# FFN edge sort inside the joint GNN-and-sort stage: the low-digit one-hot goes from the Vector engine to the Scalar engine, and three tiles per block instead of two are placed by matmul

A Trainium2 kernel in raw Bass, reviewed for correctness before it was run.

## The reference

~~~python
import numpy as np
import jax
import jax.numpy as jnp
def _softmax(x, axis=-1):
    return jax.nn.softmax(x, axis=axis)
def _gelu(x):
    return jax.nn.gelu(x, approximate=True)
def _silu(x):
    return jax.nn.silu(x)
def _sigmoid(x):
    return jax.nn.sigmoid(x)
def _layernorm(x, axis=-1, eps=1e-05):
    m = jnp.mean(x, axis=axis, keepdims=True)
    v = jnp.var(x, axis=axis, keepdims=True)
    return (x - m) / jnp.sqrt(v + eps)
def _scatter_add(tgt, idx, src, axis=0):
    return tgt.at[idx].add(src)
def _segment_sum(src, seg, n):
    return jax.ops.segment_sum(src, seg, n)
kernel_name = 'mk_gps_d1_gnn_r8_913955'
def setup_inputs(seed: int=0):
    np.random.seed(seed)
    _w = jnp.asarray
    def _rec_inputs():
        import jax
        import jax.numpy as jnp
        _gk = jax.random.key(seed)
        x = -0.0003713 + 1 * jax.random.normal(jax.random.fold_in(_gk, 1), (6250, 256), jnp.float32)
        src = jax.random.randint(jax.random.fold_in(_gk, 2), (100000,), 0, 6250, jnp.int32)
        dst = jax.random.randint(jax.random.fold_in(_gk, 3), (100000,), 0, 6250, jnp.int32)
        _o = jnp.argsort(dst, stable=True)
        src = src[_o]
        dst = dst[_o]
        return (x, src, dst)
    x, src, dst = _rec_inputs()
    def _L0_gnn_setup():
        import jax, jax.numpy as jnp
        import numpy as np
        N = 6250
        E = 100000
        DIN = 256
        DOUT = 64
        H = 4
        NEG_SLOPE = 0.01
        key = jax.random.key(seed)
        k0, k1, k2, k3, k4 = jax.random.split(key, 5)
        h = jax.random.normal(k0, (N, DIN), dtype=jnp.float32)
        src = jax.random.randint(k1, (E,), 0, N)
        dst = jax.random.randint(k2, (E,), 0, N)
        W = jax.random.normal(k3, (H, DOUT, DIN), dtype=jnp.float32) * np.float32(np.sqrt(2.0) * np.sqrt(2.0 / (DIN + DOUT)))
        att = jax.random.normal(k4, (H, 2 * DOUT), dtype=jnp.float32) * np.float32(np.sqrt(2.0) * np.sqrt(2.0 / (2 * DOUT + 1)))
        return {'h': h, 'src': src, 'dst': dst, 'W': W, 'att': att}
    _L0_gnn_all = _L0_gnn_setup()
    _L0_gnn_in = {k: v for k, v in _L0_gnn_all.items() if k in ('W', 'att')}
    del _L0_gnn_all
    def _L0_mix_setup():
        import jax, jax.numpy as jnp
        import numpy as np
        HEADS = 8
        DIM_HEAD = 32
        SCALE = DIM_HEAD ** (-0.5)
        EPS = 1e-05
        def _layernorm_gamma(x, gamma):
            mu = jnp.mean(x, axis=-1, keepdims=True)
            var = jnp.var(x, axis=-1, keepdims=True)
            return (x - mu) * jax.lax.rsqrt(var + EPS) * gamma
        key = jax.random.key(seed)
        k1, k2, k3 = jax.random.split(key, 3)
        B, N, D = (8, 2048, 256)
        hidden = HEADS * DIM_HEAD
        x = jax.random.normal(k1, (B, N, D), dtype=jnp.float32)
        Wqkv = jax.random.normal(k2, (D, 3 * hidden), dtype=jnp.float32) * D ** (-0.5)
        Wout = jax.random.normal(k3, (hidden, D), dtype=jnp.float32) * hidden ** (-0.5)
        gamma = jnp.ones((D,), dtype=jnp.float32)
        return {'x': x, 'Wqkv': Wqkv, 'Wout': Wout, 'gamma': gamma}
    _L0_mix_all = _L0_mix_setup()
    _L0_mix_in = {k: v for k, v in _L0_mix_all.items() if k in ('Wqkv', 'Wout', 'gamma')}
    del _L0_mix_all
    def _L0_ffn_setup():
        import jax, jax.numpy as jnp
        import numpy as np
        B, N, D = (16, 512, 256)
        NUM_EXPERTS, TOP_K, HEADS = (4, 2, 4)
        N_EDGES = 131072
        LN_EPS = 1e-05
        def _layernorm(x, g, b):
            mu = x.mean(-1, keepdims=True)
            var = ((x - mu) ** 2).mean(-1, keepdims=True)
            return (x - mu) * jax.lax.rsqrt(var + LN_EPS) * g + b
        def _forward(x, edge_index, W_gat, att_src, att_dst, b_gat, ln_gamma, ln_beta, W1, b1, W2, b2):
            Bc, Nc, Dc = x.shape
            M = Bc * Nc
            x_flat = x.reshape(M, Dc)
            h = (x_flat @ W_gat).reshape(M, HEADS, NUM_EXPERTS)
            loops = jnp.arange(M, dtype=edge_index.dtype)
            src = jnp.concatenate([edge_index[0], loops])
            dst = jnp.concatenate([edge_index[1], loops])
            a_src = (h * att_src).sum(-1)
            a_dst = (h * att_dst).sum(-1)
            e = jax.nn.leaky_relu(a_src[src] + a_dst[dst], negative_slope=0.2)
            e_max = jax.ops.segment_max(e, dst, num_segments=M)
            ee = jnp.exp(e - e_max[dst])
            denom = jax.ops.segment_sum(ee, dst, num_segments=M)
            alpha = ee / (denom[dst] + 1e-16)
            msg = h[src] * alpha[:, :, None]
            agg = jax.ops.segment_sum(msg, dst, num_segments=M).reshape(M, HEADS * NUM_EXPERTS) + b_gat
            scores = _layernorm(agg, ln_gamma, ln_beta).reshape(M, HEADS, NUM_EXPERTS).mean(1)
            scores = scores.reshape(Bc, Nc, NUM_EXPERTS)
            topk_s, topk_i = jax.lax.top_k(scores, TOP_K)
            w = jax.nn.softmax(topk_s, axis=-1)
            out = jnp.zeros_like(x)
            for ei in range(NUM_EXPERTS):
                g = jnp.where(topk_i == ei, w, 0.0).sum(-1)
                hh = jax.nn.gelu(x @ W1[ei] + b1[ei], approximate=False)
                out = out + g[..., None] * (hh @ W2[ei] + b2[ei])
            return out
        key = jax.random.key(seed)
        ks = jax.random.split(key, 8)
        s = 0.05
        return {'x': jax.random.normal(ks[0], (B, N, D), jnp.float32), 'W_gat': jax.random.normal(ks[1], (D, HEADS * NUM_EXPERTS), jnp.float32) * s, 'att_src': jax.random.normal(ks[2], (HEADS, NUM_EXPERTS), jnp.float32) * s, 'att_dst': jax.random.normal(ks[3], (HEADS, NUM_EXPERTS), jnp.float32) * s, 'b_gat': jnp.zeros((HEADS * NUM_EXPERTS,), jnp.float32), 'ln_gamma': jnp.ones((HEADS * NUM_EXPERTS,), jnp.float32), 'ln_beta': jnp.zeros((HEADS * NUM_EXPERTS,), jnp.float32), 'W1': jax.random.normal(ks[4], (NUM_EXPERTS, D, 2 * D), jnp.float32) * s, 'b1': jnp.zeros((NUM_EXPERTS, 2 * D), jnp.float32), 'W2': jax.random.normal(ks[5], (NUM_EXPERTS, 2 * D, D), jnp.float32) * s, 'b2': jnp.zeros((NUM_EXPERTS, D), jnp.float32), 'edge_index': jax.random.randint(ks[6], (2, N_EDGES), 0, B * N, jnp.int32)}
    _L0_ffn_all = _L0_ffn_setup()
    _L0_ffn_in = {k: v for k, v in _L0_ffn_all.items() if k in ('W_gat', 'att_src', 'att_dst', 'b_gat', 'ln_gamma', 'ln_beta', 'W1', 'b1', 'W2', 'b2', 'edge_index')}
    del _L0_ffn_all
    return {'x': x, 'src': src, 'dst': dst, 'L0_gnn_W': _L0_gnn_in['W'], 'L0_gnn_att': _L0_gnn_in['att'], 'L0_mix_Wqkv': _L0_mix_in['Wqkv'], 'L0_mix_Wout': _L0_mix_in['Wout'], 'L0_mix_gamma': _L0_mix_in['gamma'], 'L0_ffn_W_gat': _L0_ffn_in['W_gat'], 'L0_ffn_att_src': _L0_ffn_in['att_src'], 'L0_ffn_att_dst': _L0_ffn_in['att_dst'], 'L0_ffn_b_gat': _L0_ffn_in['b_gat'], 'L0_ffn_ln_gamma': _L0_ffn_in['ln_gamma'], 'L0_ffn_ln_beta': _L0_ffn_in['ln_beta'], 'L0_ffn_W1': _L0_ffn_in['W1'], 'L0_ffn_b1': _L0_ffn_in['b1'], 'L0_ffn_W2': _L0_ffn_in['W2'], 'L0_ffn_b2': _L0_ffn_in['b2'], 'L0_ffn_edge_index': _L0_ffn_in['edge_index']}
def reference(x, src, dst, L0_gnn_W, L0_gnn_att, L0_mix_Wqkv, L0_mix_Wout, L0_mix_gamma, L0_ffn_W_gat, L0_ffn_att_src, L0_ffn_att_dst, L0_ffn_b_gat, L0_ffn_ln_gamma, L0_ffn_ln_beta, L0_ffn_W1, L0_ffn_b1, L0_ffn_W2, L0_ffn_b2, L0_ffn_edge_index):
    import jax
    import jax.numpy as jnp
    def _L0_gnn_ref(h, src, dst, W, att):
        import jax, jax.numpy as jnp
        import numpy as np
        N = 6250
        E = 100000
        DIN = 256
        DOUT = 64
        H = 4
        NEG_SLOPE = 0.01
        z = jnp.einsum('ni,hoi->hno', h, W)
        a_src, a_dst = (att[:, :DOUT], att[:, DOUT:])
        e_src = jnp.einsum('hno,ho->hn', z, a_src)
        e_dst = jnp.einsum('hno,ho->hn', z, a_dst)
        e = e_src[:, src] + e_dst[:, dst]
        e = jnp.where(e > 0, e, NEG_SLOPE * e)
        def per_head(e_h, z_h):
            m = jax.ops.segment_max(e_h, dst, num_segments=N)
            m = jnp.where(jnp.isfinite(m), m, 0.0)
            ex = jnp.exp(e_h - m[dst])
            den = jax.ops.segment_sum(ex, dst, num_segments=N)
            alpha = ex / jnp.maximum(den[dst], jnp.float32(1e-16))
            return jax.ops.segment_sum(alpha[:, None] * z_h[src], dst, num_segments=N)
        out = jax.vmap(per_head)(e, z)
        return jnp.transpose(out, (1, 0, 2)).reshape(N, H * DOUT)
    def _L0_mix_ref(x, Wqkv, Wout, gamma):
        import jax, jax.numpy as jnp
        import numpy as np
        HEADS = 8
        DIM_HEAD = 32
        SCALE = DIM_HEAD ** (-0.5)
        EPS = 1e-05
        def _layernorm_gamma(x, gamma):
            mu = jnp.mean(x, axis=-1, keepdims=True)
            var = jnp.var(x, axis=-1, keepdims=True)
            return (x - mu) * jax.lax.rsqrt(var + EPS) * gamma
        B, N, D = x.shape
        qkv = x @ Wqkv
        q, k, v = jnp.split(qkv, 3, axis=-1)
        def to_heads(t):
            return t.reshape(B, N, HEADS, DIM_HEAD).transpose(0, 2, 1, 3)
        q, k, v = map(to_heads, (q, k, v))
        q = jax.nn.softmax(q, axis=-1) * SCALE
        k = jax.nn.softmax(k, axis=2)
        context = jnp.einsum('bhnd,bhne->bhde', k, v)
        out = jnp.einsum('bhde,bhnd->bhne', context, q)
        out = out.transpose(0, 2, 1, 3).reshape(B, N, HEADS * DIM_HEAD)
        out = out @ Wout
        return _layernorm_gamma(out, gamma)
    def _L0_ffn_ref(x, W_gat, att_src, att_dst, b_gat, ln_gamma, ln_beta, W1, b1, W2, b2, edge_index):
        import jax, jax.numpy as jnp
        import numpy as np
        B, N, D = (16, 512, 256)
        NUM_EXPERTS, TOP_K, HEADS = (4, 2, 4)
        N_EDGES = 131072
        LN_EPS = 1e-05
        def _layernorm(x, g, b):
            mu = x.mean(-1, keepdims=True)
            var = ((x - mu) ** 2).mean(-1, keepdims=True)
            return (x - mu) * jax.lax.rsqrt(var + LN_EPS) * g + b
        def _forward(x, edge_index, W_gat, att_src, att_dst, b_gat, ln_gamma, ln_beta, W1, b1, W2, b2):
            Bc, Nc, Dc = x.shape
            M = Bc * Nc
            x_flat = x.reshape(M, Dc)
            h = (x_flat @ W_gat).reshape(M, HEADS, NUM_EXPERTS)
            loops = jnp.arange(M, dtype=edge_index.dtype)
            src = jnp.concatenate([edge_index[0], loops])
            dst = jnp.concatenate([edge_index[1], loops])
            a_src = (h * att_src).sum(-1)
            a_dst = (h * att_dst).sum(-1)
            e = jax.nn.leaky_relu(a_src[src] + a_dst[dst], negative_slope=0.2)
            e_max = jax.ops.segment_max(e, dst, num_segments=M)
            ee = jnp.exp(e - e_max[dst])
            denom = jax.ops.segment_sum(ee, dst, num_segments=M)
            alpha = ee / (denom[dst] + 1e-16)
            msg = h[src] * alpha[:, :, None]
            agg = jax.ops.segment_sum(msg, dst, num_segments=M).reshape(M, HEADS * NUM_EXPERTS) + b_gat
            scores = _layernorm(agg, ln_gamma, ln_beta).reshape(M, HEADS, NUM_EXPERTS).mean(1)
            scores = scores.reshape(Bc, Nc, NUM_EXPERTS)
            topk_s, topk_i = jax.lax.top_k(scores, TOP_K)
            w = jax.nn.softmax(topk_s, axis=-1)
            out = jnp.zeros_like(x)
            for ei in range(NUM_EXPERTS):
                g = jnp.where(topk_i == ei, w, 0.0).sum(-1)
                hh = jax.nn.gelu(x @ W1[ei] + b1[ei], approximate=False)
                out = out + g[..., None] * (hh @ W2[ei] + b2[ei])
            return out
        return _forward(x, edge_index, W_gat, att_src, att_dst, b_gat, ln_gamma, ln_beta, W1, b1, W2, b2)
    xn = _layernorm(x, axis=-1)
    x = x + _L0_gnn_ref(xn, src, dst, L0_gnn_W, L0_gnn_att) + _L0_mix_ref(xn[None], L0_mix_Wqkv, L0_mix_Wout, L0_mix_gamma)[0]
    x = x + _L0_ffn_ref(_layernorm(x, axis=-1)[None], L0_ffn_W_gat, L0_ffn_att_src, L0_ffn_att_dst, L0_ffn_b_gat, L0_ffn_ln_gamma, L0_ffn_ln_beta, L0_ffn_W1, L0_ffn_b1, L0_ffn_W2, L0_ffn_b2, L0_ffn_edge_index)[0]
    return x
_drawn_inputs = setup_inputs
def setup_inputs(seed=0):
    import zlib
    import numpy as np
    out = dict(_drawn_inputs(seed))
    spreads = {'L0_mix_gamma': (1.0, 0.2),
     'L0_ffn_b_gat': (0.0, 0.1),
     'L0_ffn_ln_gamma': (1.0, 0.2),
     'L0_ffn_ln_beta': (0.0, 0.1),
     'L0_ffn_b1': (0.0, 0.1),
     'L0_ffn_b2': (0.0, 0.1)}
    factors = {}
    for name, (base, spread) in spreads.items():
        noise = np.random.default_rng([zlib.crc32(name.encode()), seed]).standard_normal(out[name].shape)
        drawn = base * np.exp(spread * noise) if base else spread * noise
        out[name] = jnp.asarray(drawn.astype(out[name].dtype))
    for name, factor in factors.items():
        out[name] = (out[name] * factor).astype(out[name].dtype)
    return out
~~~

## The kernel before

This version passed the check below.

Parts that the change does not touch are left out, as marked.

~~~python
from contextlib import ExitStack
import concourse.bass as bass
from concourse import mybir
P = 128
N = 6250
NT = (N + P - 1) // P
NPAD = NT * P
LAST = N - (NT - 1) * P
D = 256
H = 4
EPS = 1e-5
NEG = -1.0e30
NOWHERE = 1 << 20
HIS = 64
MIX_HEADS, MIX_DIM = 8, 32
EXPERTS, HIDDEN = 4, 512
FFN_BLOCK = 7
F32 = mybir.dt.float32
BF16 = mybir.dt.bfloat16
FP16 = mybir.dt.float16
I32 = mybir.dt.int32
ALU = mybir.AluOpType
ACT = mybir.ActivationFunctionType
AX = mybir.AxisListType.X
class Graph:
    def __init__(self, name, edges, width, chunk, cols, slope):
        self.name, self.edges, self.width, self.chunk, self.cols, self.slope = name, edges, width, chunk, cols, slope
        self.per_head = cols // H
        self.chunks = width // chunk
        self.row = cols + H
        self.state = cols + 2 * H
        assert width % chunk == 0 and self.chunks % 2 == 0 and P * width >= edges
GNN = Graph("gnn", 100000, 784, 14, 256, 0.01)
FFN = Graph("ffn", 131072, 1024, 16, 16, 0.2)
SORT_BLOCKS = P
SORT_TILES = FFN.width // P
PUT_TILES = 2
def first(i):
    return isinstance(i, int) and i == 0
def in_pairs(eng, count, step):
    for s in range(2):
        step(s, 0, s)
    with eng.Fori(1, count // 2) as i:
        for s in range(2):
            step(i * 2 + s, i, s)
    if count % 2:
        step(count - 1, count // 2, 0)
def in_two_stages(eng, count, front, back):
    def step(t, i, s):
        front(t, i, s)
        if not first(t):
            back(t - 1, i - 1 if s == 0 else i, 1 - s)
    in_pairs(eng, count, step)
    back(count - 1, (count - 1) // 2, (count - 1) % 2)
def tile_rows(t):
    return LAST if isinstance(t, int) and t == NT - 1 else P
def heads(ap, per_head):
    return ap.unsqueeze(2).to_broadcast([P, H, per_head])
class Kernel:
    def __init__(self, nc, io):
        self.nc, self.io = nc, io
# ... lines 62 to 64 left out
    def sb(self, stack, name, shape, dt=F32):
        return stack.enter_context(self.nc.sbuf_tensor(f"{self.part}_{name}", list(shape), dt))
    def several(self, stack, name, *shapes):
        sizes = [1] * len(shapes)
        for n, shape in enumerate(shapes):
# ... lines 70 to 81 left out
    def ps(self, stack, name, shape, dt=F32):
        return stack.enter_context(self.nc.psum_tensor(f"{self.part}_{name}", list(shape), dt))
    def sem(self, stack, name):
        sem = self.nc.alloc_semaphore(f"{self.part}_{name}")
# ... lines 86 to 93 left out
    def dram(self, name, shape, dt=F32):
        t = self.nc.dram_tensor(name, list(shape), dt, kind="Internal").ap()
        self.scratch[name] = t
        return t
    def setup(self):
        nc, io, keep = self.nc, self.io, self.keep
        self.ident = self.sb(keep, "ident", [P, P])
        self.ones = self.sb(keep, "ones", [P, P])
        self.below = self.sb(keep, "below", [P, P])
        self.ed = {g.name: self.sb(keep, f"ed_{g.name}", [P, NT, H]) for g in (GNN, FFN)}
# ... lines 104 to 116 left out
        self.kmax = self.sb(keep, "kmax", [P, D])
        ident, ones, below = self.ident, self.ones, self.below
        with ExitStack() as here:
            block = here.enter_context(nc.Block())
            @block.gpsimd
            def _(pool):
                pool.memset(ident[:, :], 0.0)
                pool.memset(ones[:, :], 1.0)
                pool.drain()
                pool.affine_select(out=ident[:, :], in_=ident[:, :], compare_op=ALU.not_equal, fill=1.0,
                                   base=0, pattern=[[-1, P]], channel_multiplier=1)
                pool.affine_select(out=below[:, :], in_=ones[:, :], compare_op=ALU.is_gt, fill=0.0,
                                   base=0, pattern=[[1, P]], channel_multiplier=-1)
            @block.vector
            def _(dve):
# ... lines 132 to 135 left out
    def load_x(self, stack):
        nc, x = self.nc, self.io["x"]
        self.X = self.sb(stack, "X", [P, NT, D])
        X = self.X
# ... lines 140 to 151 left out
    def segments(self, g, dst):
        nc = self.nc
        W = g.width
        U = 16
        groups = W // U
        with ExitStack() as here:
# ... lines 158 to 160 left out
            iota_i = self.sb(here, "iota_i", [P, P], I32)
            iota = self.sb(here, "iota", [P, P], BF16)
            oh_lo, oh_hi = self.sb(here, "oh_lo", [P, 2, U, P], BF16), self.sb(here, "oh_hi", [P, 2, U, HIS], BF16)
            (cnt, tot, run, base, nz, end, t1, t2, q1, q2) = self.several(
                here, "nodes_small",
                [P, HIS],
# ... lines 167 to 178 left out
            padded, loaded, iota_made = self.sem(here, "padded"), self.sem(here, "dst_loaded"), self.sem(here, "iota_made")
            hot, counted = self.sem(here, "hot"), self.sem(here, "counted")
            cnt_ready, prefixed = self.sem(here, "cnt_ready"), self.sem(here, "prefixed")
            lo_ready, lo_stored = self.sem(here, "lo_ready"), self.sem(here, "lo_stored")
# ... lines 183 to 204 left out
            def _(pool):
                pool.iota(iota_i[:, :], pattern=[[1, P]], base=0, channel_multiplier=0)
                pool.drain()
                pool.tensor_copy(iota[:, :], iota_i[:, :]).then_inc(iota_made, 1)
            @block.tensor
            def _(pe):
                def step(n, i, s):
                    pe.wait_ge(hot, n + 1)
                    for u in range(U):
                        mm = pe.matmul(hist[:, :], oh_lo[:, s, u, :], oh_hi[:, s, u, :],
# ... lines 215 to 218 left out
                pe.matmul(pre[:, :], self.below[:, :], cnt[:, :], start=True, stop=True)
                pe.matmul(total[:, :], self.ones[:, :], cnt[:, :], start=True, stop=True).then_inc(prefixed, 1)
            @block.vector
            def _(dve):
# ... lines 223 to 234 left out
                def step(n, i, s):
                    if not first(i):
                        dve.wait_ge(counted, n - 1)
                    for out, part, size in ((oh_lo, lo, P), (oh_hi, hi, HIS)):
                        ins = dve.tensor_tensor(out[:, s, :, :], iota[:, 0:size].unsqueeze(1).to_broadcast([P, U, size]),
                                                part[:, bass.ds(n * U, U)].unsqueeze(2).to_broadcast([P, U, size]),
                                                ALU.is_equal)
                    ins.then_inc(hot, 1)
                in_pairs(dve, groups, step)
                dve.wait_ge(counted, groups)
# ... lines 245 to 247 left out
                dve.drain()
                dve.tensor_tensor_scan(run[:, :], self.ones[:, 0:HIS], tot[:, :], 0.0, ALU.mult, ALU.add)
                dve.drain()
                dve.tensor_tensor(run[:, :], run[:, :], tot[:, :], ALU.subtract)
# ... lines 252 to 254 left out
                if g is FFN:
                    dve.tensor_copy(self.base_ffn[:, :], run[:, :])
                dve.tensor_copy(base[:, :], run[:, 0:NT])
                dve.tensor_scalar(nz[:, :], cnt[:, 0:NT], 1.0, None, ALU.min)
                dve.tensor_tensor(end[:, :], run[:, 0:NT], cnt[:, 0:NT], ALU.add)
# ... lines 260 to 278 left out
                def index(out, value, valid):
# ... lines 280 to 285 left out
                    dve.drain()
                row_of(q1, base)
                row_of(q2, end)
                index(self.seg_at[g.name], base, nz)
                index(self.end_at[g.name], end, nz)
                dve.tensor_tensor(q1[:, :], q2[:, :], q1[:, :], ALU.is_gt)
# ... lines 292 to 295 left out
    def norm_stats(self, stack):
# ... lines 297 to 299 left out
        with ExitStack() as here:
            (mv, st, mv7, eps, std) = self.several(
                here, "stat_parts",
                [P, NT, 2],
# ... lines 304 to 325 left out
            def _(act):
                act.wait_ge(stats_done, 1)
                act.activation(std[:, :], mv[:, :, 1], ACT.Sqrt, bias=eps[:, 0:1]).then_inc(root_done, 1)
        return mean, rstd
    def project(self):
        nc, io = self.nc, self.io
        ident, ones = self.ident, self.ones
        kmax = self.kmax
        with ExitStack() as here:
# ... lines 335 to 338 left out
            wqkv = self.sb(here, "wqkv", [P, 2, 3 * D])
            (xn, xt) = self.several(
                here, "turned_rows",
                [P, 2, D],
                [P, 2, 2, P])
            (z_row, qkv, km) = self.several(
                here, "kmax_parts",
                [P, 2, D + 2 * H],
# ... lines 347 to 474 left out
    def mix(self, room):
        nc, io = self.nc, self.io
        ident, ones, kmax = self.ident, self.ones, self.kmax
        SCALE = MIX_DIM ** -0.5
        G = 7
# ... lines 480 to 482 left out
        with ExitStack() as here:
            (loaded, made, wout, gamma, bmask, ctx, rden, cw, qt, mx, sm, st, mv, mv7, std, eps) = self.several(
                here, "mix_parts",
                [P, 2, G * 2 * D],
# ... lines 487 to 540 left out
            def _(pe):
                def context(g, i, s):
                    pe.wait_ge(k_exp, g + 1)
                    for u in range(G):
# ... lines 545 to 547 left out
                        for j in range(2):
                            cols = slice(j * P, (j + 1) * P)
                            pe.matmul(pc[j][:, 0:P], kv(s)[0:rows, u, D + j * P:D + (j + 1) * P], tiles(made, s)[0:rows, u, cols],
                                      start=head, stop=tail, skip_group_check=True)
                            mm = pe.matmul(pd[j][:, 0:1], tiles(made, s)[0:rows, u, cols], ones[0:rows, 0:1],
                                           start=head, stop=tail, skip_group_check=True)
                    mm.then_inc(summed, 1)
# ... lines 555 to 582 left out
            def _(act):
# ... lines 584 to 603 left out
                act.wait_ge(var_ready, 1)
                act.activation(std[:, :], mv[:, :, 1], ACT.Sqrt, bias=eps[:, 0:1]).then_inc(std_ready, 1)
            @block.vector
            def _(dve):
# ... lines 608 to 686 left out
    def sort_columns(self, stack):
        nc, io = self.nc, self.io
        W, T = FFN.width, SORT_TILES
        ident = self.ident
        dst, src = io["L0_ffn_edge_index"][1, :], io["L0_ffn_edge_index"][0, :]
        flat = "p a b -> p (a b)"
        self.dcol, self.src_lo, self.src_hi = self.several(stack, "columns", [P, T, P], [P, T, P], [P, T, P])
        self.lo, self.hi = self.sb(stack, "lo", [P, T, P], BF16), self.sb(stack, "hi", [P, T, P], BF16)
        dcol, src_lo, src_hi, lo, hi = self.dcol, self.src_lo, self.src_hi, self.lo, self.hi
# ... lines 696 to 724 left out
                dve.drain()
                dve.tensor_copy(hif[:, :], di[:, :])
                dve.drain()
                dve.tensor_copy(hi[:, :, :].rearrange(flat), hif[:, :])
                dve.scalar_tensor_tensor(lo[:, :, :].rearrange(flat), hif[:, :], -float(P),
                                         dcol[:, :, :].rearrange(flat), ALU.mult, ALU.add)
                dve.wait_ge(raw_loaded, 32)
                dve.tensor_scalar(rawf[:, :], raw[:, :], float(N - 1), None, ALU.min).then_inc(raw_ready, 1)
                dve.wait_ge(raw_turned, 2)
                dve.tensor_copy(di[:, :], turned)
                dve.tensor_copy(src_lo[:, :, :].rearrange(flat), turned)
                dve.drain()
                dve.tensor_scalar(di[:, :], di[:, :], (HIS - 1) * P, None, ALU.bitwise_and)
                dve.drain()
                dve.tensor_copy(src_hi[:, :, :].rearrange(flat), di[:, :])
                dve.drain()
                dve.tensor_tensor(src_lo[:, :, :].rearrange(flat), src_lo[:, :, :].rearrange(flat),
                                  src_hi[:, :, :].rearrange(flat), ALU.subtract)
    def sort_parts(self, stack):
        nc, io = self.nc, self.io
        W, T = FFN.width, SORT_TILES
        assert W == 1 << 10
        dst = io["L0_ffn_edge_index"][1, :]
        dcol, src_lo, src_hi, lo, hi = self.dcol, self.src_lo, self.src_hi, self.lo, self.hi
        iota_w, iota_b, iota_p, earlier = self.iota_w, self.iota_b, self.iota_p, self.earlier
        (oht, intra, slot, to_p, to_w, free_sb, looked) = self.several(
            stack, "sort_small",
            [P, 2, W],
            [P, 2, T],
            [P, 2, T],
            [P, PUT_TILES],
            [P, PUT_TILES],
            [P, 2, HIS],
            [P, T, HIS])
        row_d, row_lo = self.sb(stack, "row_d", [P, 2, W], I32), self.sb(stack, "row_lo", [P, 2, W], I32)
        oh_lo, oh_hi = self.sb(stack, "oh_lo", [P, 2, T, P], BF16), self.sb(stack, "oh_hi", [P, 2, T, HIS], BF16)
        equal = self.sb(stack, "equal", [P, T, P], BF16)
        pos_i, part_i, low_i = (self.sb(stack, n, [P, PUT_TILES], I32) for n in ("pos_i", "part_i", "low_i"))
        S, Q = T - PUT_TILES, PUT_TILES
        oh_w = self.sb(stack, "oh_w", [P, 2 * Q, W], FP16)
        oh_p, put_lo, put_hi = (self.sb(stack, n, [P, 2 * Q, P], FP16) for n in ("oh_p", "put_lo", "put_hi"))
        away_at, away_src = self.sb(stack, "away_at", [P, 2, S], I32), self.sb(stack, "away_src", [P, 2, S], I32)
        free = self.ps(stack, "free", [P, 512])
        at = self.ps(stack, "at", [P, 2, T, HIS])
        placed = self.ps(stack, "placed", [P, W])
        names = ("hot", "table_ready", "looked_up", "table_next", "hot_w", "put_ready", "away_ready",
                 "scatter_begun", "back_in")
        (hot, table_ready, looked_up, table_next, hot_w, put_ready, away_ready, scatter_begun, back_in) = \
            (self.sem(stack, n) for n in names)
        put_done = [self.sem(stack, f"put_done{s}") for s in range(2)]
        scattered = [self.sem(stack, f"scattered{s}") for s in range(2)]
        rows_in = [self.sem(stack, f"rows_in{s}") for s in range(2)]
        class Steps:
            def sp_load(sp, b, i, s):
                if not first(i):
                    sp.wait_ge(hot, b - 1)
                sp.dma_start(row_d[:, s, :], dst[bass.ds(b * W, W)].partition_broadcast(P)).then_inc(rows_in[s], 16)
                sp.dma_start(row_lo[:, s, :], self.lo_dram[bass.ds(b, 1), :].rearrange("a w -> (a w)")
                             .partition_broadcast(P)).then_inc(rows_in[s], 16)
            def dve_prepare(dve, b, i, s):
                dve.drain()
                dve.wait_ge(rows_in[s], i * 32 + 32)
                if not first(i):
                    dve.wait_ge(looked_up, b * T - T)
                dve.tensor_scalar(oht[:, s, :], row_lo[:, s, :], iota_p[:, 0:1], None, ALU.is_equal)
                for out, part, size in ((oh_lo, lo, P), (oh_hi, hi, HIS)):
                    dve.tensor_tensor(out[:, s, :, :], iota_b[:, 0:size].unsqueeze(1).to_broadcast([P, T, size]),
                                      part[:, :, bass.ds(b, 1)].to_broadcast([P, T, size]), ALU.is_equal)
                for j in range(T):
                    ins = dve.scalar_tensor_tensor(equal[:, j, :], row_d[:, s, j * P:(j + 1) * P], dcol[:, j, bass.ds(b, 1)],
                                                   earlier[:, :], ALU.is_equal, ALU.mult, accum_out=intra[:, s, j:j + 1])
                ins.then_inc(hot, 1)
            def pe_start(pe):
                pe.matmul(free[:, 0:HIS], self.ident[:, :], self.base_ffn[:, :], start=True, stop=False,
                          skip_group_check=True).then_inc(table_next, 1)
            def pe_rank(pe, b, s):
                pe.wait_ge(hot, b + 1)
                for j in range(T):
                    pe.wait_ge(table_ready, b * T + (j + 1))
                    pe.matmul(free[:, 0:HIS], oh_lo[:, s, j, :], oh_hi[:, s, j, :], start=False, stop=False,
                              skip_group_check=True).then_inc(table_next, 1)
                    pe.matmul(at[:, s, j, :], oht[:, s, j * P:(j + 1) * P], free_sb[:, j % 2, :],
                              start=True, stop=True, skip_group_check=True).then_inc(looked_up, 1)
            def act_tables(act, b):
                for j in range(T):
                    act.wait_ge(table_next, b * T + (j + 1))
                    act.activation(free_sb[:, j % 2, :], free[:, 0:HIS], ACT.Copy).then_inc(table_ready, 1)
            def dve_positions(dve, b, s, turn):
                dve.wait_ge(looked_up, b * T + T)
                for j in range(T):
                    dve.tensor_tensor_reduce(looked[:, j, :], at[:, s, j, :], oh_hi[:, s, j, :], 1.0, 0.0,
                                             ALU.mult, ALU.add, slot[:, s, j:j + 1])
                dve.drain()
                dve.tensor_tensor(pos_i[:, :], slot[:, s, 0:Q], intra[:, s, 0:Q], ALU.add)
                if not first(turn):
                    dve.wait_ge(scattered[s], turn * (16 * S))
                dve.tensor_tensor(away_at[:, s, :], slot[:, s, Q:T], intra[:, s, Q:T], ALU.add)
                dve.tensor_tensor(away_src[:, s, :], src_lo[:, Q:T, bass.ds(b, 1)].rearrange("p t b -> p (t b)"),
                                  src_hi[:, Q:T, bass.ds(b, 1)].rearrange("p t b -> p (t b)"), ALU.add) \
                   .then_inc(away_ready, 1)
                dve.drain()
                dve.tensor_scalar(part_i[:, :], pos_i[:, :], 10, None, ALU.logical_shift_right)
# ... lines 827 to 833 left out
                for n in range(Q):
                    dve.tensor_scalar(oh_w[:, s * Q + n, :], iota_w[:, :], to_w[:, n:n + 1], None, ALU.is_equal)
                    dve.tensor_scalar(oh_p[:, s * Q + n, :], iota_w[:, 0:P], to_p[:, n:n + 1], None, ALU.is_equal) \
                       .then_inc(hot_w, 1)
            def act_sources(act, b, s):
                for n in range(Q):
                    act.wait_ge(hot_w, b * Q + (n + 1))
                    act.activation(put_hi[:, s * Q + n, :], oh_p[:, s * Q + n, :], ACT.Copy, scale=src_hi[:, n, bass.ds(b, 1)])
                    act.activation(put_lo[:, s * Q + n, :], oh_p[:, s * Q + n, :], ACT.Copy, scale=src_lo[:, n, bass.ds(b, 1)]) \
                       .then_inc(put_ready, 1)
            def pool_scatter(pool, bound, b, s):
                pool.wait_ge(away_ready, b + 1)
                pool.sem_inc(scatter_begun, 1)
                for j in range(S):
                    pool.indirect_dma_start(
# ... lines 849 to 851 left out
            def pe_put(pe, b, s, head, tail):
                for n in range(Q):
                    pe.wait_ge(put_ready, b * Q + (n + 1))
                    for half in range(2):
                        cols = slice(half * 512, (half + 1) * 512)
# ... lines 857 to 861 left out
            def sp_back(sp):
                for s in range(2):
                    sp.wait_ge(scattered[s], SORT_BLOCKS // 2 * (16 * S))
                sp.dma_start(row_d[:, 0, :], self.sorted_dram.rearrange("(p w) a -> p (w a)", w=W)).then_inc(back_in, 16)
            def dve_take(dve):
                for s in range(2):
                    dve.wait_ge(put_done[s], SORT_BLOCKS // 2)
                dve.tensor_copy(row_lo[:, 0, :], placed[:, :])
                dve.wait_ge(back_in, 16)
                dve.drain()
                dve.tensor_tensor(self.edge_src["ffn"][:, 0:W], row_lo[:, 0, :], row_d[:, 0, :], ALU.add)
        return Steps
    def starts(self, g, stack):
        nc = self.nc
        W = g.width
        ident, ones = self.ident, self.ones
        seg_dram = self.seg_dram[g.name]
        neg = self.sb(stack, "neg", [P, W])
# ... lines 880 to 884 left out
        with ExitStack() as mine:
            (seg_rows, seg, same, last, chain, carry_in, lastt) = self.several(
                mine, "start_parts",
                [P, NT, 1 + H],
# ... lines 889 to 949 left out
            def _(pe):
                pe.wait_ge(last_ready, 1)
                pe.transpose(pa[0:H, :], last[:, :], ident[:, :])
                pe.matmul(pb[0:H, :], ones[:, 0:H], diag[:, :], start=True, stop=True).then_inc(spread, 1)
                pe.wait_ge(chained, 1)
                pe.transpose(pa[:, 0:H], chain[:, 0:P], ident[0:H, 0:H]).then_inc(turned, 1)
    def chunk_parts(self, g, stack, fin, finm):
        W, T, C, R, S, K = g.width, g.chunk, g.cols, g.row, g.state, g.per_head
        neg, ed, src = self.neg, self.ed_edge, self.edge_src[g.name]
        idx = self.sb(stack, "idx", [P, 2, T], I32)
        (e, m, dl, pm, w, r) = self.several(
            stack, "chunk_parts",
            [P, H, T],
# ... lines 963 to 1051 left out
    def carry(self, g, fin, finm):
        nc = self.nc
        C, S, K = g.cols, g.state, g.per_head
        ident, ones, whole_neg, carry_dram = self.ident, self.ones, self.whole_neg, self.carry_dram[g.name]
        with ExitStack() as mine:
            groups = [(a, min(a + P, C)) for a in range(0, C, P)] + [(C, C + H)]
            (mt, ms, wn_row, f0, f1, f1c, diag2, spread_w, acc, keep_row, run, table) = self.several(
                mine, "carry_parts",
                [H, P],
# ... lines 1061 to 1072 left out
            names = ("sel_made", "diag_ready", "spread", "max_ready", "f_ready", "f_turned", "fin_ready", "fin_turned", "run_ready",
                     "run_turned", "table_ready", "table_out")
            sel_made, diag_ready, spread, max_ready, f_ready, f_turned, fin_ready, fin_turned, run_ready, run_turned, table_ready, table_out = \
                (self.sem(mine, n) for n in names)
            block = mine.enter_context(nc.Block())
            @block.gpsimd
            def _(pool):
                pool.memset(spread_w[:, :], 1.0)
                pool.drain()
                pool.affine_select(out=spread_w[:, 0:C], in_=spread_w[:, 0:C], compare_op=ALU.is_ge, fill=0.0,
                                   base=0, pattern=[[1, C]], channel_multiplier=-K)
                pool.drain()
                pool.affine_select(out=spread_w[:, 0:C], in_=spread_w[:, 0:C], compare_op=ALU.is_gt, fill=0.0,
                                   base=K, pattern=[[-1, C]], channel_multiplier=K)
                pool.affine_select(out=spread_w[:, C:C + H], in_=spread_w[:, C:C + H], compare_op=ALU.is_equal, fill=0.0,
                                   base=0, pattern=[[1, H]], channel_multiplier=-1).then_inc(sel_made, 1)
            @block.tensor
            def _(pe):
                pe.wait_ge(diag_ready, 1)
                pe.transpose(pa[0:H, 0:P], finm[:, :], ident[:, :])
                pe.matmul(pb[0:H, 0:P], ones[:, 0:H], diag2[:, :], start=True, stop=True).then_inc(spread, 1)
                pe.wait_ge(max_ready, 1)
                pe.transpose(pc[:, 0:H], ms[:, 0:P], ident[0:H, 0:H])
# ... lines 1096 to 1109 left out
            def _(dve):
# ... lines 1111 to 1135 left out
                    dve.tensor_tensor_scan(run[0:b - a, n, 1:P + 1], keep_row[0:b - a, :], acc[0:b - a, :], 0.0,
                                           ALU.mult, ALU.add).then_inc(run_ready, 1)
                    dve.drain()
                dve.wait_ge(run_turned, 1)
                dve.tensor_copy(table[:, 0:C + H], pc[:, 0:C + H]).then_inc(table_ready, 1)
            @block.scalar
            def _(act):
                act.wait_ge(max_ready, 1)
                act.activation(f0[:, :], f0[:, :], ACT.Exp)
                act.activation(f1[:, :], f1[:, :], ACT.Exp).then_inc(f_ready, 1)
            @block.sync
            def _(sp):
                sp.wait_ge(table_ready, 1)
                sp.dma_start(carry_dram[:, :], table[:, :]).then_inc(table_out, 16)
                sp.wait_ge(table_out, 16)
    def gnn_and_sort(self, fin, finm):
        nc = self.nc
        W = FFN.width
        steps = SORT_BLOCKS // 2 - 1
        both = GNN.chunks // 2 - 1
        assert 2 * both <= steps
        with ExitStack() as here:
            iota_i, iota_pi = self.sb(here, "iota_i", [P, P], I32), self.sb(here, "iota_pi", [P, 1], I32)
            self.iota_w, self.iota_b = self.sb(here, "iota_w", [P, W], FP16), self.sb(here, "iota_b", [P, P], BF16)
            self.iota_p, self.earlier = self.several(here, "sort_constants", [P, 1], [P, P])
            iota_w = self.iota_w
            with ExitStack() as mine:
                iota_l, nothing = self.sb(mine, "iota_l", [P, W], I32), self.sb(mine, "nothing", [P, W], I32)
                zeroed, cleared = self.sem(mine, "zeroed"), self.sem(mine, "cleared")
                block = mine.enter_context(nc.Block())
                @block.vector
                def _(dve):
                    dve.memset(nothing[:, :], 0).then_inc(zeroed, 1)
                @block.sync
                def _(sp):
                    sp.wait_ge(zeroed, 1)
                    sp.dma_start(self.sorted_dram.rearrange("(p w) a -> p (w a)", w=W), nothing[:, :]).then_inc(cleared, 16)
                    sp.wait_ge(cleared, 16)
                @block.gpsimd
                def _(pool):
                    pool.iota(iota_l[:, :], pattern=[[1, W]], base=0, channel_multiplier=0)
                    pool.iota(iota_pi[:, :], pattern=[[0, 1]], base=0, channel_multiplier=1)
                    pool.affine_select(out=self.earlier[:, :], in_=self.ones[:, :], compare_op=ALU.is_gt, fill=0.0,
                                       base=0, pattern=[[-1, P]], channel_multiplier=1)
                    pool.drain()
                    pool.tensor_copy(iota_w[:, :], iota_l[:, :])
                    pool.tensor_copy(self.iota_b[:, :], iota_l[:, 0:P])
                    pool.tensor_copy(self.iota_p[:, :], iota_pi[:, :])
            self.part = "stage1"
            edge = self.chunk_parts(GNN, here, fin, finm)
            sort = self.sort_parts(here)
            block = here.enter_context(nc.Block())
            @block.gpsimd
            def _(pool):
                bound, places = pool.to_reg(NPAD - 1), pool.to_reg(P * W - 1)
                for s in range(2):
                    edge.pool_gather(pool, bound, s, s)
                sort.pool_scatter(pool, places, 0, 0)
                edge.pool_gather(pool, bound, 2, 0)
                with pool.Fori(1, both) as i:
                    for s in range(2):
                        k = i * 2 + (s - 1)
                        edge.pool_gather(pool, bound, i * 2 + (s + 1), 1 - s)
                        sort.pool_scatter(pool, places, k * 2 - 1, 1)
                        sort.pool_scatter(pool, places, k * 2, 0)
                edge.pool_gather(pool, bound, GNN.chunks - 1, 1)
                with pool.Fori(2 * both - 1, steps + 1) as k:
                    sort.pool_scatter(pool, places, k * 2 - 1, 1)
                    sort.pool_scatter(pool, places, k * 2, 0)
                sort.pool_scatter(pool, places, SORT_BLOCKS - 1, 1)
            @block.sync
            def _(sp):
# ... lines 1208 to 1214 left out
                        k = i * 2 + s
                        sort.sp_load(sp, k * 2, k, 0)
                        sort.sp_load(sp, k * 2 + 1, k, 1)
                        edge.sp_store(sp, i * 2 + s, s)
                with sp.Fori(2 * both + 2, steps + 1) as k:
                    sort.sp_load(sp, k * 2, k, 0)
                    sort.sp_load(sp, k * 2 + 1, k, 1)
                edge.sp_end(sp)
                sort.sp_back(sp)
            @block.tensor
            def _(pe):
                sort.pe_start(pe)
                sort.pe_rank(pe, 0, 0)
                sort.pe_rank(pe, 1, 1)
                sort.pe_put(pe, 0, 0, True, False)
                with pe.Fori(1, steps + 1) as k:
                    sort.pe_rank(pe, k * 2, 0)
                    sort.pe_put(pe, k * 2 - 1, 1, False, False)
                    sort.pe_rank(pe, k * 2 + 1, 1)
                    sort.pe_put(pe, k * 2, 0, False, False)
                sort.pe_put(pe, SORT_BLOCKS - 1, 1, False, True)
            @block.scalar
            def _(act):
                def sort_pair(k):
                    sort.act_tables(act, k * 2)
                    sort.act_sources(act, k * 2 - 1, 1)
                    sort.act_tables(act, k * 2 + 1)
                    sort.act_sources(act, k * 2, 0)
                sort.act_tables(act, 0)
                sort.act_tables(act, 1)
                sort.act_sources(act, 0, 0)
                for c in range(2):
                    edge.act_exps(act, c)
                    edge.act_rows(act, c, 0, c)
                with act.Fori(1, both + 1) as i:
                    for s in range(2):
                        edge.act_exps(act, i * 2 + s)
                        sort_pair(i * 2 + (s - 1))
                        edge.act_rows(act, i * 2 + s, i, s)
                with act.Fori(2 * both + 1, steps + 1) as k:
                    sort_pair(k)
                sort.act_sources(act, SORT_BLOCKS - 1, 1)
            @block.vector
            def _(dve):
                edge.dve_start(dve)
                sort.dve_prepare(dve, 0, 0, 0)
                sort.dve_prepare(dve, 1, 0, 1)
                sort.dve_positions(dve, 0, 0, 0)
                for c in range(2):
                    edge.dve_logits(dve, c, 0, c)
                    edge.dve_weigh(dve, c, c)
                    edge.dve_scan(dve, c, c)
                def two_steps(i):
                    for s in range(2):
# ... lines 1269 to 1287 left out
    def ffn_and_experts(self, fin, finm, xt_all):
        nc, io = self.nc, self.io
        FT = HIDDEN // P
        B = FFN_BLOCK
        HALF = B * P // 2
        blocks = NT // B
        EH = FT * 2
        pairs = FFN.chunks // 2
        assert blocks * EXPERTS <= pairs
        with ExitStack() as here:
# ... lines 1298 to 1346 left out
            def _(pe):
                pe.wait_ge(w_loaded, 16 * EXPERTS * (3 + FT))
                def step(b, e, q):
# ... lines 1350 to 1360 left out
                    for t in range(B):
                        slot = (e * B + t) % 4
                        if not (begun(q, e) and t < 4):
                            pe.wait_ge(out_used, q * B + (t - 3))
                        pe.matmul(po[:, slot, 0:D], self.ones[0:1, :], b2[:, e, :], start=True, stop=False)
                        for f in range(FT):
                            mm = pe.matmul(po[:, slot, 0:D], hid[:, f, t * P:(t + 1) * P], w2[:, e, f, :],
# ... lines 1368 to 1371 left out
            def _(act):
# ... lines 1373 to 1376 left out
                def step(b, e, q):
# ... lines 1378 to 1380 left out
                    for f in range(FT):
                        for half in range(2):
                            n = f * 2 + half
                            act.wait_ge(hid_made, q * EH + (n + 1))
                            act.activation(hid[:, f, half * HALF:(half + 1) * HALF], ph[:, n % 4, 0:HALF],
                                           ACT.Gelu, bias=b1[:, e, f:f + 1]).then_inc(hid_ready, 1)
                    chunk(q * 2 + 1, q, 1)
                def rest(i):
# ... lines 1389 to 1411 left out
    def combine(self, gate, out):
        nc = self.nc
        B = FFN_BLOCK
# ... lines 1415 to 1455 left out
    def gather_nodes(self, g, own=None, agg=None):
        nc = self.nc
        C, S, K = g.cols, g.state, g.per_head
        G = 7
# ... lines 1460 to 1462 left out
        with ExitStack() as here:
            idx = self.sb(here, "idx", [P, 2, 2, G], I32)
            st = self.sb(here, "st", [P, 2, G, 2, S])
            d = self.sb(here, "d", [P, 2, 3, G, H])
            (mstar, ya, yb, den, den2) = self.several(
                here, "node_parts",
                [P, G, H],
# ... lines 1470 to 1554 left out
    def project_ffn(self, own_h, own_m, xt_all):
        nc, io = self.nc, self.io
        C = FFN.cols
        ident = self.ident
        with ExitStack() as here:
# ... lines 1560 to 1562 left out
            wt = self.sb(here, "w_turned_sb", [C, 2, P])
            (xn, xt, rows, own) = self.several(
                here, "row_parts",
                [P, 2, D],
# ... lines 1567 to 1658 left out
    def route(self, agg, gate):
        nc, io = self.nc, self.io
        C = FFN.cols
        with ExitStack() as here:
# ... lines 1663 to 1686 left out
            def _(act):
                act.wait_ge(var_ready, 1)
                act.activation(std[:, :], var[:, :], ACT.Sqrt, bias=eps[:, 0:1], scale=1.0 / C).then_inc(std_ready, 1)
                act.wait_ge(diff_ready, 1)
                act.activation(ex[:, :], ex[:, :], ACT.Exp).then_inc(ex_ready, 1)
# ... lines 1692 to 1803 left out
_INS = ['x', 'src', 'dst', 'L0_gnn_W', 'L0_gnn_att', 'L0_mix_Wqkv', 'L0_mix_Wout', 'L0_mix_gamma', 'L0_ffn_W_gat',
        'L0_ffn_att_src', 'L0_ffn_att_dst', 'L0_ffn_b_gat', 'L0_ffn_ln_gamma', 'L0_ffn_ln_beta', 'L0_ffn_W1',
        'L0_ffn_b1', 'L0_ffn_W2', 'L0_ffn_b2', 'L0_ffn_edge_index']
def kernel(**inputs):
# ... lines 1808 to 1813 left out
    for name in _INS:
        a = _np.ascontiguousarray(inputs[name])
        arrays[f"in_{name}_dram"] = a
        io[name] = nc.dram_tensor(f"in_{name}_dram", a.shape, _mybir.dt.from_np(a.dtype), kind="ExternalInput").ap()
    out = nc.dram_tensor("out_0_dram", (N, D), _mybir.dt.float32, kind="ExternalOutput").ap()
# ... lines 1819 to 1822 left out
~~~

## The change

The Vector engine is the busy one while the FFN edges are sorted beside the GNN chunks, so the 1024-wide one-hot `oht` is built on the Scalar engine instead. It is computed as `Relu(1 - (row_lo - p)^2)`, using a per-partition `-p` bias, and a new semaphore `oht_ready` tells the Tensor engine and the row loader when it is done. `PUT_TILES` rises from 2 to 3, so each block places three tiles with matmuls and sends only five through indirect scatters on the GpSimd queue.

~~~diff
--- before.py
+++ after.py
@@ -33,9 +33,9 @@
 GNN = Graph("gnn", 100000, 784, 14, 256, 0.01)
 FFN = Graph("ffn", 131072, 1024, 16, 16, 0.2)
 SORT_BLOCKS = P
 SORT_TILES = FFN.width // P
-PUT_TILES = 2
+PUT_TILES = 3
 def first(i):
     return isinstance(i, int) and i == 0
 def in_pairs(eng, count, step):
     for s in range(2):
@@ -745,9 +745,9 @@
         W, T = FFN.width, SORT_TILES
         assert W == 1 << 10
         dst = io["L0_ffn_edge_index"][1, :]
         dcol, src_lo, src_hi, lo, hi = self.dcol, self.src_lo, self.src_hi, self.lo, self.hi
-        iota_w, iota_b, iota_p, earlier = self.iota_w, self.iota_b, self.iota_p, self.earlier
+        iota_w, iota_b, minus_p, earlier = self.iota_w, self.iota_b, self.minus_p, self.earlier
         (oht, intra, slot, to_p, to_w, free_sb, looked) = self.several(
             stack, "sort_small",
             [P, 2, W],
             [P, 2, T],
@@ -766,40 +766,47 @@
         away_at, away_src = self.sb(stack, "away_at", [P, 2, S], I32), self.sb(stack, "away_src", [P, 2, S], I32)
         free = self.ps(stack, "free", [P, 512])
         at = self.ps(stack, "at", [P, 2, T, HIS])
         placed = self.ps(stack, "placed", [P, W])
-        names = ("hot", "table_ready", "looked_up", "table_next", "hot_w", "put_ready", "away_ready",
+        names = ("hot", "oht_ready", "table_ready", "looked_up", "table_next", "hot_w", "put_ready", "away_ready",
                  "scatter_begun", "back_in")
-        (hot, table_ready, looked_up, table_next, hot_w, put_ready, away_ready, scatter_begun, back_in) = \
+        (hot, oht_ready, table_ready, looked_up, table_next, hot_w, put_ready, away_ready, scatter_begun, back_in) = \
             (self.sem(stack, n) for n in names)
         put_done = [self.sem(stack, f"put_done{s}") for s in range(2)]
         scattered = [self.sem(stack, f"scattered{s}") for s in range(2)]
         rows_in = [self.sem(stack, f"rows_in{s}") for s in range(2)]
         class Steps:
             def sp_load(sp, b, i, s):
                 if not first(i):
                     sp.wait_ge(hot, b - 1)
+                    sp.wait_ge(oht_ready, b - 1)
                 sp.dma_start(row_d[:, s, :], dst[bass.ds(b * W, W)].partition_broadcast(P)).then_inc(rows_in[s], 16)
                 sp.dma_start(row_lo[:, s, :], self.lo_dram[bass.ds(b, 1), :].rearrange("a w -> (a w)")
                              .partition_broadcast(P)).then_inc(rows_in[s], 16)
             def dve_prepare(dve, b, i, s):
                 dve.drain()
                 dve.wait_ge(rows_in[s], i * 32 + 32)
                 if not first(i):
                     dve.wait_ge(looked_up, b * T - T)
-                dve.tensor_scalar(oht[:, s, :], row_lo[:, s, :], iota_p[:, 0:1], None, ALU.is_equal)
                 for out, part, size in ((oh_lo, lo, P), (oh_hi, hi, HIS)):
                     dve.tensor_tensor(out[:, s, :, :], iota_b[:, 0:size].unsqueeze(1).to_broadcast([P, T, size]),
                                       part[:, :, bass.ds(b, 1)].to_broadcast([P, T, size]), ALU.is_equal)
                 for j in range(T):
                     ins = dve.scalar_tensor_tensor(equal[:, j, :], row_d[:, s, j * P:(j + 1) * P], dcol[:, j, bass.ds(b, 1)],
                                                    earlier[:, :], ALU.is_equal, ALU.mult, accum_out=intra[:, s, j:j + 1])
                 ins.then_inc(hot, 1)
+            def act_onehot(act, b, i, s):
+                act.wait_ge(rows_in[s], i * 32 + 32)
+                if not first(i):
+                    act.wait_ge(looked_up, b * T - T)
+                act.activation(oht[:, s, :], row_lo[:, s, :], ACT.Square, bias=minus_p[:, 0:1])
+                act.activation(oht[:, s, :], oht[:, s, :], ACT.Relu, scale=-1.0, bias=self.ones[:, 0:1]).then_inc(oht_ready, 1)
             def pe_start(pe):
                 pe.matmul(free[:, 0:HIS], self.ident[:, :], self.base_ffn[:, :], start=True, stop=False,
                           skip_group_check=True).then_inc(table_next, 1)
             def pe_rank(pe, b, s):
                 pe.wait_ge(hot, b + 1)
+                pe.wait_ge(oht_ready, b + 1)
                 for j in range(T):
                     pe.wait_ge(table_ready, b * T + (j + 1))
                     pe.matmul(free[:, 0:HIS], oh_lo[:, s, j, :], oh_hi[:, s, j, :], start=False, stop=False,
                               skip_group_check=True).then_inc(table_next, 1)
@@ -1156,9 +1163,9 @@
         assert 2 * both <= steps
         with ExitStack() as here:
             iota_i, iota_pi = self.sb(here, "iota_i", [P, P], I32), self.sb(here, "iota_pi", [P, 1], I32)
             self.iota_w, self.iota_b = self.sb(here, "iota_w", [P, W], FP16), self.sb(here, "iota_b", [P, P], BF16)
-            self.iota_p, self.earlier = self.several(here, "sort_constants", [P, 1], [P, P])
+            self.minus_p, self.earlier = self.several(here, "sort_constants", [P, 1], [P, P])
             iota_w = self.iota_w
             with ExitStack() as mine:
                 iota_l, nothing = self.sb(mine, "iota_l", [P, W], I32), self.sb(mine, "nothing", [P, W], I32)
                 zeroed, cleared = self.sem(mine, "zeroed"), self.sem(mine, "cleared")
@@ -1173,15 +1180,15 @@
                     sp.wait_ge(cleared, 16)
                 @block.gpsimd
                 def _(pool):
                     pool.iota(iota_l[:, :], pattern=[[1, W]], base=0, channel_multiplier=0)
-                    pool.iota(iota_pi[:, :], pattern=[[0, 1]], base=0, channel_multiplier=1)
+                    pool.iota(iota_pi[:, :], pattern=[[0, 1]], base=0, channel_multiplier=-1)
                     pool.affine_select(out=self.earlier[:, :], in_=self.ones[:, :], compare_op=ALU.is_gt, fill=0.0,
                                        base=0, pattern=[[-1, P]], channel_multiplier=1)
                     pool.drain()
                     pool.tensor_copy(iota_w[:, :], iota_l[:, :])
                     pool.tensor_copy(self.iota_b[:, :], iota_l[:, 0:P])
-                    pool.tensor_copy(self.iota_p[:, :], iota_pi[:, :])
+                    pool.tensor_copy(self.minus_p[:, :], iota_pi[:, :])
             self.part = "stage1"
             edge = self.chunk_parts(GNN, here, fin, finm)
             sort = self.sort_parts(here)
             block = here.enter_context(nc.Block())
@@ -1235,14 +1242,18 @@
                 sort.pe_put(pe, SORT_BLOCKS - 1, 1, False, True)
             @block.scalar
             def _(act):
                 def sort_pair(k):
+                    sort.act_onehot(act, k * 2, k, 0)
                     sort.act_tables(act, k * 2)
                     sort.act_sources(act, k * 2 - 1, 1)
+                    sort.act_onehot(act, k * 2 + 1, k, 1)
                     sort.act_tables(act, k * 2 + 1)
                     sort.act_sources(act, k * 2, 0)
-                sort.act_tables(act, 0)
-                sort.act_tables(act, 1)
+                for s in range(2):
+                    sort.act_onehot(act, s, 0, s)
+                for s in range(2):
+                    sort.act_tables(act, s)
                 sort.act_sources(act, 0, 0)
                 for c in range(2):
                     edge.act_exps(act, c)
                     edge.act_rows(act, c, 0, c)
~~~

## The check

The check is the build for the chip, then a run in the instruction-level simulator with its race detector on. The run must end, and the outputs must be finite and agree with the reference within bounds. The ways it can end:

A. it passes
B. a data race: two accesses to the same memory (SBUF, PSUM or DRAM) that nothing orders, a PSUM bank conflict among them
C. a semaphore race: a wait that different increments can meet, or an increment or clear that is not ordered with a wait and can change what the wait sees
D. deadlock or hang: instructions wait on each other for ever, whether the build finds the cycle, the simulator stops, or the run times out
E. NaN or inf turns up in an output or on the way
F. wrong values: finite, but they differ from the reference by more than the check allows
G. a read of memory that was never written or still holds another tile's data, or an access out of bounds
H. the build refuses the kernel: no space, an operand or instruction that the hardware rules do not allow, or a check of the builder such as low-precision accumulation
I. the chip stops the program with an error

## The review, before the run

**Scalar engine, inside `act_onehot`.** Two instructions run back to back. `act.activation(oht[:, s, :], row_lo[:, s, :], ACT.Square, bias=minus_p[:, 0:1])` writes 1024 fp32 per partition. The next, `act.activation(oht[:, s, :], oht[:, s, :], ACT.Relu, ...)`, reads and overwrites those same bytes.

Between them there is no drain, no semaphore and no other instruction. Program order on one pipelined engine does not order a read after the previous instruction's write. The Trainium skill's VectorE page reports stale same-engine reads without a semaphore, including a ScalarE accumulator output used by the next op.

The rest of the file follows that rule. `sort_columns` drains between `tensor_copy(di)` and the in-place `tensor_scalar(di)`. The `spread_w` chain on GpSimd drains between its dependent selects. `dve_prepare` opens with `dve.drain()`. No visible older Scalar code has a dependent pair, so nothing shows this engine to be exempt. The pair first runs at `sort.act_onehot(act, s, 0, s)` with s = 0.

**`oht` across engines.** PE reads it after `pe.wait_ge(oht_ready, b + 1)`, and the increment sits on the Relu. Reuse of slot s waits for `looked_up >= b*T - T`, which covers the lookups of blocks 0 to b-2. Safe.

**`row_lo`.**
- The readers moved to ACT, which waits for `rows_in[s] >= i*32 + 32` (two DMAs of 16).
- The refill for block b waits for both `hot >= b - 1` and `oht_ready >= b - 1`, so block b-2 is finished on DVE and ACT. No later increment can meet either engine's `rows_in` wait early.
- `dve_take` overwrites slot 0 at the end. It waits for `put_done`, which follows PE's ranking of blocks 126 and 127, which waited for `oht_ready`. Safe.

**`oh_lo`, `oh_hi`, `intra`.** They are still made by DVE, still published by `hot`, and PE still waits for it.

**Deadlock.**
- In `sort_pair(k)`, ACT makes one-hot 2k before tables 2k, and 2k+1 before tables 2k+1. PE's wait for each block's `oht_ready` therefore does not depend on ACT passing that block's `table_next` waits.
- One-hot 2k needs lookups through block 2k-2, already driven by earlier tables. One-hot 2k+1 needs block 2k-1, also earlier.
- SP loads a pair one step ahead, in the step that stores chunk 2i+s. It needs ACT's pair k-1, which lies between that chunk's exps and its rows. The store comes later still, so no cycle appears.
- The prologue makes one-hots 0 and 1 and the loops cover pairs 1 to 63, giving 128 increments of `oht_ready`.

**`PUT_TILES = 3`.** Q = 3 and S = 5. `hot_w` and `put_ready` use b*Q, `scattered` uses 16*S, and the slots use s*Q+n in buffers of 2*Q. The visible code is fully parametric. PE's put loop body is partly hidden, but its loop and waits use Q.

**Space.** `oh_w` grows from 8 to 12 KiB per partition, and the three small fp16 buffers by 512 bytes each, about 5.5 KiB in all. The total for this stage cannot be read from the shown code, so a refusal is possible. PSUM is unchanged.

**Constants.** `minus_p` is written in the earlier nested Block, just as `iota_p` was. `channel_multiplier=-1` gives -p. `ones[:, 0:1]` is long-lived.

**Numerics.** Differences stay within ±127 and squares within 16129, so fp32 is exact. `1 - 0` gives 1, and anything else gives at most 0, which Relu clears. High source digits are multiples of 128 below 6272, exact in fp16. The int32 input should convert on read, as engine streams do.

The place that deserves the least trust is the dependent Square and Relu pair on `oht`.

A 0.21, B 0.63, C 0.02, D 0.03, E 0.01, F 0.02, G 0.01, H 0.06, I 0.01

Forecast: B

## The result

The version failed with a data race.

~~~text
RaceCondition: Single-core race (core 0)
READ(stage1_sort_small) without proper synchronization with prior op WRITE(stage1_sort_small) which is Activation instruction #202, but this READ is only synchronized with Activation instructions through #201.
Prior Instruction I-1964 : ACT Activation wait:S[stage1_rows_in0]>=32 out=[dt.float32@stage1_sort_small_set:[[2726, 128], [1, 1024]]] in=[dt.int32@stage1_row_lo_set:[[2048, 128], [1, 1024]], dt.float32@iotas_sort_constants_set:[[129, 128], [1, 1]], 1, 0] func=ActivationFunctionType.Square 
Current Instruction I-1965 : ACT Activation out=[dt.float32@stage1_sort_small_set:[[2726, 128], [1, 1024]]] in=[dt.float32@stage1_sort_small_set:[[2726, 128], [1, 1024]], dt.float32@setup_ones_set:[[128, 128], [1, 1]], -1, 0] func=ActivationFunctionType.Relu  update:S[stage1_oht_ready]++1
~~~

## The repair

A later version passed the same check. Against the failing version:

~~~diff
--- before.py
+++ after.py
@@ -793,18 +793,19 @@
                 for j in range(T):
                     ins = dve.scalar_tensor_tensor(equal[:, j, :], row_d[:, s, j * P:(j + 1) * P], dcol[:, j, bass.ds(b, 1)],
                                                    earlier[:, :], ALU.is_equal, ALU.mult, accum_out=intra[:, s, j:j + 1])
                 ins.then_inc(hot, 1)
             def act_onehot(act, b, i, s):
                 act.wait_ge(rows_in[s], i * 32 + 32)
                 if not first(i):
                     act.wait_ge(looked_up, b * T - T)
                 act.activation(oht[:, s, :], row_lo[:, s, :], ACT.Square, bias=minus_p[:, 0:1])
+                act.drain()
                 act.activation(oht[:, s, :], oht[:, s, :], ACT.Relu, scale=-1.0, bias=self.ones[:, 0:1]).then_inc(oht_ready, 1)
             def pe_start(pe):
                 pe.matmul(free[:, 0:HIS], self.ident[:, :], self.base_ffn[:, :], start=True, stop=False,
                           skip_group_check=True).then_inc(table_next, 1)
             def pe_rank(pe, b, s):
                 pe.wait_ge(hot, b + 1)
                 pe.wait_ge(oht_ready, b + 1)
                 for j in range(T):
                     pe.wait_ge(table_ready, b * T + (j + 1))
~~~

## Why

The fault is in the new `act_onehot`, which builds `oht` in two dependent Scalar engine steps:

`act.activation(oht[:, s, :], row_lo[:, s, :], ACT.Square, bias=minus_p[:, 0:1])`

`act.activation(oht[:, s, :], oht[:, s, :], ACT.Relu, scale=-1.0, bias=self.ones[:, 0:1]).then_inc(oht_ready, 1)`

The first writes 1024 fp32 values per partition. The second reads and overwrites the same bytes, and nothing stands between the two.

The waits above the pair, on `rows_in[s]` and `looked_up`, order the Square against SP and PE. `oht_ready` is raised only by the Relu, so it orders PE and SP behind the finished pair. Neither orders the Relu behind the Square.

The message says this directly. Prior instruction I-1964 is the Square and current instruction I-1965 is the Relu. The Square is Activation instruction #202, and the Relu's read is ordered only through #201. The printed Relu carries an update of `stage1_oht_ready` and no wait.

The buffer can be identified by counting. With T = 8 and Q = 3, `sort_small` holds 2048 + 16 + 16 + 3 + 3 + 128 + 512 = 2726 floats per partition. That is the row step in all three printed access patterns on `stage1_sort_small`, and `oht` comes first in the list.

The trip can be counted too. The Square waits for `S[stage1_rows_in0]>=32`, which is `i * 32 + 32` with s = 0 and i = 0. That is the prologue call `sort.act_onehot(act, s, 0, s)` with s = 0, so the check stopped at the first use of the pair.

The old code had no such pair. `oht` was one DVE instruction, `dve.tensor_scalar(oht[:, s, :], row_lo[:, s, :], iota_p[:, 0:1], None, ALU.is_equal)`. The Scalar engine's formula needs two passes, and the second depends on the first.

The repair adds one line between them, `act.drain()`. The Trainium skill's page "PSUM — Partial Sum Buffer" says a drain waits for the engine to go fully idle. The Relu therefore starts only after the Square has written all of `oht[:, s, :]`, which covers both the read and the overwrite in place. This supplies the missing order and does not merely quiet the checker. The line sits inside `act_onehot`, so it covers all 128 blocks.

Nothing else changed in the repair. `PUT_TILES = 3`, the new waits on `oht_ready`, the order inside `sort_pair` and the negated iota stand in the version that passed, so none of them caused the failure. The build also got far enough for the race detector to run, so space was not the obstacle.

The evidence does not settle what the unrepaired pair would have computed, because the run ended at the race. Using a separate intermediate tile would still have left a dependent read needing an order (not run). A semaphore raised by the Square and waited on before the Relu should also do (not run).

## On a chip

Harm on a chip is possible in principle but not shown for this pair. The Trainium skill's page "ScalarE: Activation LUTs" says back-to-back ACTIVATEs overlap by about 93 ns, the time of roughly 112 elements at 0.833 ns each. It does not say whether that overlap falls in the fixed cost or in the element stream, so the Relu may start while some of the last of the 1024 elements are outstanding, and reading in the same order it may never catch the writes up. That arithmetic is an inference, and nothing shown guarantees the order without a drain or semaphore.

## The review in hindsight

The review was right in letter, pair and trip. The deciding step was to look between the two instructions and find "no drain, no semaphore and no other instruction", then to compare with the file's own habit of draining between dependent steps on DVE and GpSimd. It also pointed at the first use, `sort.act_onehot(act, s, 0, s)` with s = 0, which the printed wait value confirms.

The checks it marked safe, on `oht_ready` counts, `row_lo` refill, the deadlock order and the numerics, agree with the repaired version, which kept those lines and passed. The space question it left open is closed by the same run.

One small gap is that it gave the general rule for stale reads without asking how it applies to a 1024-wide read in the same order as the write. That matters for harm on a chip, not for what the checker reports.

## What to carry to other kernels

When one instruction is replaced by two on another engine, look for an operand that the second reads from the first. Semaphores before and after the pair do not order its second instruction behind its first; on the Scalar, Vector or GpSimd engine the step between needs its own drain or semaphore, even on one engine and in place. Compare with how the rest of the file separates dependent steps.
